# A change to a kernel

A Trainium2 kernel in raw Bass. Each change is traced through the code before it is run; then its result is given, and at the end why.

## The inputs

From the reference program:

~~~python
kernel_name = 'mk_seq_postln_d2_jaxref_r8_7e7147'
~~~

The reference program's inputs, by name, type and shape:

~~~text
L0_attn_x: float32 [4, 1024, 128]
L0_attn_w_qkv: float32 [128, 384]
L0_attn_w_out: float32 [128, 128]
L0_ffn_w1_w: float32 [512, 128]
L0_ffn_w1_s: float32 [512]
L0_ffn_w2_w: float32 [512, 128]
L0_ffn_w2_s: float32 [512]
L0_ffn_h1_w: float32 [512, 512]
L0_ffn_h1_s: float32 [512]
L0_ffn_h2_w: float32 [512, 512]
L0_ffn_h2_s: float32 [512]
L0_ffn_w3_w: float32 [128, 512]
L0_ffn_w3_s: float32 [128]
L1_attn_Wq: float32 [1024, 128]
L1_attn_Wk: float32 [256, 128]
L1_attn_Wv: float32 [256, 128]
L1_attn_Wo: float32 [128, 1024]
L1_ffn_W_gate: float32 [128, 8]
L1_ffn_W_in: float32 [8, 128, 512]
L1_ffn_b_in: float32 [8, 512]
L1_ffn_W_out: float32 [8, 512, 128]
L1_ffn_b_out: float32 [8, 128]
~~~

## The kernel

This version passes the check below. Parts that the changes do not touch are left out, as marked.

~~~python
import math
from contextlib import ExitStack
import numpy as np
import concourse.bass as bass
from concourse import mybir
F32 = mybir.dt.float32
BF16 = mybir.dt.bfloat16
U32 = mybir.dt.uint32
ALU = mybir.AluOpType
ACT = mybir.ActivationFunctionType
AX = mybir.AxisListType
P = 128
B, T, C = 4, 1024, 128
NT = B * T
# ... lines 15 to 18 left out
KT = T // P
QC = T // 512
# ... lines 21 to 57 left out
assert NS % NBANK == 0 and NS % NSLOT == 0 and NI % 2 == 0
CHAIN_SLOT = 7
EARLY = 3
PER_GROUP = [HALF_ITEM - EARLY, 3, 2, 2, 2, 2, 3]
assert HALF_GROUP <= CHAIN_SLOT < NG - 1 and sum(PER_GROUP) + EARLY == NI - 1
def max_work(g, first, before_last, last):
# ... lines 64 to 67 left out
    at = EARLY + sum(PER_GROUP[:g])
    return [(1, k) for k in range(0 if first and g == 0 else at, at + PER_GROUP[g])]
H1, KV1, D1 = 16, 4, 64
HALF = 64
NSTEP = 4
LATE = ["wo0", "w1", "w2", "h12", "w3", "s1", "s2", "sh1", "sh2", "s3", "wq", "wk", "wv", "wo1", "wo1s",
        "mask1", "qdec", "kdec", "bdec", "wgate", "b_in", "iota",
        "before", "token", "region", "upto", "multiples", "number"]
ARENA = 40128
NEAR = 36960
NE, TOPK = 8, 2
REGION = NT + P
# ... lines 80 to 88 stand in the diff
            return ctx.enter_context(nc.sbuf_tensor(name, shape, dt))
        def sem(name):
            return ctx.enter_context(nc.semaphore(name))
        banks = ctx.enter_context(nc.psum_tensor("banks", [P, 8, 512], F32))
        q_parts = nc.dram_tensor("q_parts", [NU, HQ, PARTS * D0, T], BF16, kind="Internal").ap()
        k_parts = nc.dram_tensor("k_parts", [NU, HQ, PARTS * D0, T], BF16, kind="Internal").ap()
        rows = nc.dram_tensor("rows", [NE * REGION + NE * P, ROW], F32, kind="Internal").ap()
        best = nc.dram_tensor("best", [TOPK * NT + 2 * NE * P, C], F32, kind="Internal").ap()
        att_t = nc.dram_tensor("att_t", [NU, HQ, D0, T], F32, kind="Internal").ap()
        att_s = nc.dram_tensor("att_s", [NU, HQ, D0, T], F32, kind="Internal").ap()
        ident = sb("ident", [P, P])
        identb = sb("identb", [P, P], BF16)
        mask_qk = sb("mask_qk", [P, P], BF16)
        mask_kq = sb("mask_kq", [P, P], BF16)
        wqkv = sb("wqkv", [P, 3 * C])
        late = {n: sb(n, list(a[n].shape)) for n in LATE}
        arena = sb("arena", [P, ARENA])
        def carve(memory, size):
            at = [0]
            def view(shape, dt=F32):
                n = int(np.prod(shape[1:]))
                words = n if dt == F32 else n // 2
                v = memory[:, at[0]:at[0] + words]
                at[0] += words
                assert at[0] <= size, at
                if dt != F32:
                    v = v.bitcast(dt)
                if len(shape) > 2:
                    names = " ".join("abcd"[:len(shape) - 1])
                    v = v.rearrange(f"p ({names}) -> p {names}", **dict(zip("abcd", shape[1:])))
                return v
            return view
        view = carve(arena[:, NEAR:ARENA], ARENA - NEAR)
# ... lines 122 to 131 left out
        both_rows = view([P, TOPK * B * ROW])
        ta = both_rows[:, 0:QC * 512].rearrange("p (a b) -> p a b", a=QC)
        x3_rows = both_rows.rearrange("p (a b c) -> p a b c", a=TOPK, b=B)
        view = carve(arena, NEAR)
# ... lines 136 to 139 left out
        sq = [view([P, HQ, T], BF16) for p in range(2)]
        sk = [view([P, HQ, T], BF16) for p in range(2)]
# ... lines 142 to 147 left out
        mrows = view([P, T], BF16)
# ... lines 149 to 169 left out
        s_hold = sem("s_hold")
# ... lines 171 to 199 left out
        def units(eng, unit):
            for u in range(2):
                unit(u, u % 2, u == 0, False, 0)
            with_loop(eng, 1, NU // 2 - 1, lambda i: [unit(2 * i + p, p, False, False, i) for p in range(2)])
            for u in range(NU - 2, NU):
                unit(u, u % 2, False, u == NU - 1, u // 2)
        def with_loop(eng, lo, hi, body):
            with eng.Fori(lo, hi) as i:
                body(i)
        view = carve(arena, NEAR)
# ... lines 210 to 227 left out
        x3 = x3_rows[:, 0, :, 0:C]
        res = view([P, B, P])
        gated = view([P, 2, 512])
        hid_both = view([P, 8 * 512])
        hid = [hid_both[:, 2048 * i:2048 * i + 2048].rearrange("p (k t) -> p k t", k=4) for i in range(2)]
        w_in = view([P, NE, 512 + C])
# ... lines 234 to 239 left out
        chosen = view([P, TOPK * B + 1, NE], BF16)
# ... lines 241 to 243 left out
        place = view([P, TOPK * B + 1, NE])
        own = view([P, TOPK * B, NE])
        slotf = view([P, TOPK * B])
        sent = view([P, TOPK * B]).bitcast(U32)
        idx8 = view([P, B, 8]).bitcast(U32)
        NITER = T // P + 2
        w_dn = late["h12"][:, :, :, :].rearrange("p i k m -> p (i k m)").rearrange("p (e m) -> p e m", e=NE)
        b_in = late["b_in"][:, :].rearrange("p (e m) -> p e m", e=NE)
        bias = gated[:, 0, 0:4 * C].rearrange("p (n c) -> p n c", n=4)
        reuse = carve(q_all.rearrange("p a b -> p (a b)"), 8 * 512)
        x_g, y_g = reuse([P, XG, ROW]), reuse([P, XG, C])
        x_gT, h_g = reuse([P, 4, P]), k_all
        mv_e, st_e = reuse([P, T // P, B, 2]), reuse([P, T // P, B, 8])
        var_e, rstd_e, less_e = (reuse([P, T // P, B]) for _ in range(3))
        reuse = carve(rot_ab, 4096)
        table = reuse([P, 2 * LATER + NE]).bitcast(U32)
        t_count, t_tiles, t_cum, t_delta = (reuse([P, NE]) for _ in range(4))
        t_start = reuse([P, NE + 1])
        t_cmp, t_sq, t_ge = reuse([P, NE, T * B // P]), reuse([P, NE, NE]), reuse([P, LATER, NE])
        t_expert, t_skip, t_row = (reuse([P, LATER]) for _ in range(3))
        STEPS_TAB = 21
        reuse = carve(arena[:, NEAR:NEAR + 1024], 1024)
        plan = reuse([P, 2 * AHEAD]).bitcast(U32)
        p_count, p_full, p_cum, p_taken, p_rest = (reuse([P, NE]) for _ in range(5))
        p_cmp, p_sq, p_ge = reuse([P, NE, T * B // P]), reuse([P, NE, NE]), reuse([P, AHEAD, NE])
        p_expert, p_skip, p_row = (reuse([P, AHEAD]) for _ in range(3))
        STEPS_PLAN = 19
        w_now = hid_both[:, 0:4 * 512].rearrange("p (k m) -> p k m", k=4)
        halves = [q_dec.rearrange("p a i b t -> p (a i b t)"), state.rearrange("p b i d -> p (b i d)"),
                  sm.rearrange("p a t -> p (a t)"), o_t.rearrange("p b i t -> p (b i t)")]
        def quarter(x, k):
            return x[:, 512 * k:512 * k + 512].rearrange("p (b t) -> p b t", b=B)
        parts = [(quarter(halves[k // 4], k % 4), quarter(halves[2 + k // 4], k % 4)) for k in range(T // P)]
        best_v = best[0:TOPK * NT, :].rearrange("(r b p h e) k -> r b h p e k", r=TOPK, b=B, p=P, h=2)
# ... lines 278 to 283 stand in the diff
        s_up, s_gelu = sem("s_up"), sem("s_gelu")
        s_down, s_y, s_bias = sem("s_down"), sem("s_y"), sem("s_bias")
        s_back = [sem(f"s_back{k}") for k in range(XG)]
        s_parts = [sem(f"s_parts{k}") for k in range(T // P)]
        s_d = sem("s_d")
        s_rstd4, s_norm = sem("s_rstd4"), sem("s_norm")
        s_out = sem("s_result")
        x_v = a["x"].rearrange("b (c p) k -> c p b k", p=P)
        out_v = out.rearrange("b (p h e) k -> b h p e k", p=P, h=2)
        att_v, sum_v = (x.rearrange("(b j) h d t -> (j h d) b t", b=B) for x in (att_t, att_s))
        lines = ["pe", "act", "dve", "pool", "attc", "xin", "rope", "swap0", "swap1", "swap2", "swap3", "scat"]
        s_line = {n: sem(f"s_{n}") for n in lines}
        s_off = sem("s_off")
        class Tape:
            def __init__(self, eng, me, it, live, before):
                self.eng, self.me, self.it, self.live, self.before = eng, me, it, live, before
                self.count = {n: 0 for n in lines}
                self.where = {}
                self.seen = {}
                self.null = 0
                self.held = []
                self.users = [{} for _ in range(8)]
                self.part = None
                self.tiles = None
                self.two = None
            def wait(self, need):
                name, ago = (need, 0) if isinstance(need, str) else need
                if ago:
                    if self.before is None:
                        return
                    line, k = self.before.where[name]
                    k -= self.before.count[line]
                else:
                    line, k = self.where[name]
                if self.seen.get(line, -10 ** 6) >= k:
                    return
                self.seen[line] = k
                unit = 1 if line in ("pe", "act", "dve", "pool") else 16
                per = self.before.count[line] if self.before else 0
                value = ((self.it - 2 * (line == "scat")) * per + k) * unit
                if isinstance(value, int) and value <= 0:
                    return
                self.eng.wait_ge(s_line[line], value)
                if self.me == "sp":
                    self.eng.sem_inc(s_hold, 1)
            def flush(self):
                if self.null:
                    per = self.before.count[self.me]
                    done = self.it * per + self.count[self.me] - self.null
                    if done > 0:
                        self.eng.wait_ge(s_line[self.me], done)
                    self.eng.sem_inc(s_line[self.me], self.null)
                    self.null = 0
            def do(self, who, name, needs, fn, line=None, apart=False):
                line = line or who
                unit = 1 if line == who else 16
                if self.me == who and self.eng is not None:
                    if self.part in self.live:
                        self.flush()
                        for n in needs:
                            self.wait(n)
                        if apart:
                            if who == "dve":
                                nc.vector.memset(spare, 0.0)
                            else:
                                self.eng.sem_inc(s_hold, 1)
                        fn().then_inc(s_line[line], unit)
                    elif line == who:
                        self.count[line] += 1
                        self.null += 1
                        self.where[name] = (line, self.count[line])
                        return
                    elif line != "scat":
                        self.eng.sem_inc(s_line[line], 16)
                self.count[line] += 1
                self.where[name] = (line, self.count[line])
# ... lines 360 to 394 left out
        def mms(pairs):
            for n, (dst, l, r) in enumerate(pairs):
                ins = nc.tensor.matmul(dst, l, r, start=(n == 0), stop=(n == len(pairs) - 1), skip_group_check=True)
            return ins
# ... lines 399 to 402 left out
        def layernorm(tp, tag, need, src, dst, dst_free, mid=None, share=1.0):
# ... lines 404 to 416 left out
        def turned(tp, tag, src, dst, dst_free, ago=0, halves=False):
# ... lines 418 to 425 left out
        def body(tp):
# ... lines 427 to 432 left out
            if tp.me == "dve" and tp.eng is not None and isinstance(it, int) and it == NITER - 2:
                planned = plan_table()
                tp.wait(("base", 1))
                tp.wait(("outproj", 1))
            def plan():
# ... lines 438 to 563 left out
            def scores1(n):
                for kp in range(2):
                    tp.do("pool", f"qdec{n}{kp}", [f"rot{4 * kp + 3}", f"attn{n - 2}" if n >= 2 else (f"attn{n + 2}", 1)],
# ... lines 567 to 570 left out
                        .to_broadcast([P, 4, 2, HALF]), ALU.mult))
                got = [tp.bank() for g in range(2)]
                def products():
                    for kp in range(2):
                        for g in range(2):
                            for i in range(2):
                                own = slice(64 * g, 64 * g + 64)
                                ins = nc.tensor.matmul(
# ... lines 579 to 581 left out
                                    start=True, stop=True, skip_group_check=True)
# ... lines 583 to 585 left out
                for g in range(2):
                    k, bk, fr = got[g]
                    tp.do("dve", f"masked{n}{g}", [f"scores{n}", prev, "swap3_2", "swap3_3"],
                          lambda: nc.vector.tensor_tensor(
                        sm[:, 2 * (n % 2) + g, :], bk, late["mask1"][:, 512 * g:512 * g + 512], ALU.mult))
                    tp.free(k, f"masked{n}{g}")
            def attend(n):
                pr, half = n % 2, n // 2
                got, grown = ([tp.bank() for i in range(2)] for j in range(2))
                assert grown[0][0] % 8 < 7
                def values():
                    for kp in range(2):
                        for i in range(2):
                            for g in range(2):
                                to, own = 64 * (g ^ i), slice(64 * i, 64 * i + 64)
                                ins = nc.tensor.matmul(
                                    got[i][1][to:to + 64, 256 * kp:256 * kp + 256], v_nat[own, n, 2 * kp + g, :],
                                    sm[own, 2 * (n % 2) + g, 256 * kp:256 * kp + 256],
                                    start=(kp == 0), stop=False, skip_group_check=True)
                    return ins
                tp.do("pe", f"pv{n}", [f"masked{n}1", f"vn{half}"] + got[0][2] + got[1][2], values, apart=True)
                def growth():
                    for kp in range(2):
                        for i in range(2):
                            for g in range(2):
                                own = slice(64 * i, 64 * i + 64)
                                ins = nc.tensor.matmul(
                                    grown[i][1][64 * g:64 * g + 64, 256 * kp:256 * kp + 256],
                                    k_nat[own, kp, n, 64 * g:64 * g + 64], v_dec[own, n % 2, kp, g, :],
                                    start=True, stop=True, skip_group_check=True)
                    return ins
                tp.do("pe", f"grow{n}", ["kn1", f"vdec{n}1"] + grown[0][2] + grown[1][2], growth, apart=True)
                def carried():
                    for blk in range(8):
                        for i in range(2):
                            for g in range(2):
                                to, own = 64 * (g ^ i), slice(64 * g, 64 * g + 64)
                                ins = nc.tensor.matmul(
                                    got[i][1][to:to + 64, HALF * blk:HALF * blk + HALF], state[own, 2 * pr + i, blk, :],
                                    q_dec[own, n % 2, blk, i, :], start=False, stop=True, skip_group_check=True)
# ... lines 626 to 628 left out
                for i in range(2):
                    k, bk, fr = got[i]
                    b = 2 * pr + i
                    tp.do("act", f"o{n}{i}", [f"attn{n}", (f"y{pr}", 1), "rotated3"], lambda: nc.scalar.copy(
                        o_t[:, b, :, HALF * half:HALF * half + HALF], bk.rearrange("p (i t) -> p i t", i=8)))
                    tp.free(k, f"o{n}{i}")
                both = banks[:, grown[0][0] % 8:grown[0][0] % 8 + 2, :]
                tp.do("dve", f"state{n}", [f"attn{n}", f"grow{n}"], lambda: last(nc.vector.scalar_tensor_tensor(
                    out=state[:, 2 * pr:2 * pr + 2, blk, :], in0=state[:, 2 * pr:2 * pr + 2, blk, :],
                    scalar=late["bdec"][:, blk:blk + 1], in1=both[:, :, D1 * blk:D1 * blk + D1],
                    op0=ALU.mult, op1=ALU.add) for blk in range(8)))
                for k, bk, fr in grown:
                    tp.free(k, f"state{n}")
            def project1(pr):
                k, bk, fr = tp.bank()
                tp.do("pe", f"y{pr}", [f"o{2 + pr}1"] + fr, lambda: last(mms(
                    [(bk[:, b * P:(b + 1) * P], o_t[:, 2 * pr + b, i, :], late["wo1s" if b else "wo1"][:, i, :])
                     for i in range(8)]) for b in range(2)))
                tp.do("dve", f"res3_{pr}", [f"y{pr}", ("norm2", 1)], lambda: nc.vector.tensor_tensor(
                    res[:, 2 * pr:2 * pr + 2, :], bk[:, 0:2 * P].rearrange("p (b c) -> p b c", b=2),
# ... lines 649 to 657 stand in the diff
            attend(1)
            scores1(3)
            scale_v(3)
            attend(2)
            attend(3)
            for n in range(3):
                plan()
            for new, old in (("scores_last", "scores3"), ("vdec_last", "vdec31"), ("qdec_last", "qdec31"),
                             ("attn_last", "pv3"), ("grow_last", "grow3"), ("kt_last", "kt1")):
# ... lines 667 to 672 stand in the diff
            tp.do("dve", "weighed", ["inverse", "att_in"], lambda: nc.vector.tensor_tensor(
                att_c, att_c, sum_c, ALU.mult))
            tp.part = "front"
            tile2(0)
            tp.part = "rear"
            project1(1)
            tp.part = "front"
            tile2(1)
            tp.part = "rear"
            if tp.tiles:
                tp.tiles.first_up()
            layernorm(tp, 3, "res3_1", res, x3, [("scatter7", 1)], lambda: slot(0, "sp", "pe", "act", "dve"),
                      share=0.5)
            slot(0, "y", "pool")
            slot(1, "sp", "pe", "act", "dve")
            for n in range(3):
                plan()
            tp.do("act", "x3_again", ["norm3", ("scatter7", 1)], lambda: nc.scalar.copy(x3_rows[:, 1, :, 0:C], x3))
# ... lines 691 to 695 left out
            tp.do("dve", "res1", ["outproj", "x_in"], lambda: nc.vector.tensor_tensor(
                x_in, bk.rearrange("p (b c) -> p b c", b=B), x_in, ALU.add))
            tp.free(k, "res1")
            layernorm(tp, 1, "res1", x_in, x_in, [])
            if tp.eng is not None and isinstance(it, int) and it == 0:
                prepare(tp.me)
            def choose():
# ... lines 703 to 706 left out
                tp.do("dve", "logit", ["gate"], lambda: nc.vector.tensor_scalar(
                    logit.rearrange("p b e -> p (b e)"), bk[:, 0:32], 2.0, None, ALU.mult))
# ... lines 709 to 713 left out
                tp.do("dve", "gap", ["top"], lambda: nc.vector.tensor_tensor(
                    expd, top8[:, :, 1], top8[:, :, 0], ALU.subtract))
                tp.do("pool", "exp", ["gap"], lambda: nc.gpsimd.tensor_tensor(
                    wgt[:, 1, :], euler[:, :], expd, ALU.pow))
                tp.do("dve", "indexf", ["index"], lambda: nc.vector.tensor_copy(idxf, idx8))
                tp.do("dve", "onehot", ["indexf", ("count", 1)], lambda: last(nc.vector.tensor_tensor(
# ... lines 720 to 722 left out
            def shares():
                tp.do("dve", "denom", ["exp"], lambda: nc.vector.tensor_scalar(
                    wgt[:, 0, :], wgt[:, 1, :], 1.0, None, ALU.add))
                tp.do("dve", "first", ["denom"], lambda: nc.vector.reciprocal(wgt[:, 0, :], wgt[:, 0, :]))
                tp.do("dve", "second", ["first"], lambda: nc.vector.tensor_tensor(
                    wgt[:, 1, :], wgt[:, 1, :], wgt[:, 0, :], ALU.mult))
            def route():
                k, bk, fr = tp.bank()
                def count():
                    flat = chosen.rearrange("p g e -> p (g e)")
                    n = (TOPK * B + 1) * NE
                    ins = nc.tensor.matmul(bk[:, 0:n], below, flat, start=True, stop=False, skip_group_check=True)
                    for g in range(1, TOPK * B + 1):
                        ins = nc.tensor.matmul(bk[:, NE * g:n], ones, flat[:, 0:n - NE * g], start=False,
                                               stop=(g == TOPK * B), skip_group_check=True)
                    return ins
                tp.do("pe", "count", ["onehot"] + fr, count)
                tp.do("dve", "place", ["count", ("base", 1)], lambda: nc.vector.tensor_tensor(
                    place, bk[:, 0:(TOPK * B + 1) * NE].rearrange("p (g e) -> p g e", e=NE),
                    base.rearrange("p (o e) -> p o e", o=1).to_broadcast([P, TOPK * B + 1, NE]), ALU.add))
                tp.free(k, "place")
                tp.do("dve", "own", ["place"], lambda: nc.vector.tensor_tensor(
                    own, place[:, 0:TOPK * B, :], chosen[:, 0:TOPK * B, :], ALU.mult))
                tp.do("dve", "base", ["place"], lambda: nc.vector.tensor_copy(base, place[:, TOPK * B, :]))
                tp.do("dve", "slotf", ["own"], lambda: nc.vector.tensor_reduce(slotf, own, AX.X, ALU.add))
# ... lines 748 to 762 left out
            slot(2, "sp", "pe", "dve", "y", "pool")
            choose()
            slot(3, "sp", "pe", "act", "dve", "y", "pool")
# ... lines 766 to 770 left out
            tp.do("pe", "down0", ["gelu2_3"] + fr, lambda: last(mms(
                [(bk[:, t * P:(t + 1) * P], hid[0][:, kk, t * P:(t + 1) * P], late["w3"][:, kk, :])
                 for kk in range(4)]) for t in range(B)))
            tp.do("dve", "res2", ["down0", "norm3"], lambda: nc.vector.tensor_tensor(
                res, bk.rearrange("p (b c) -> p b c", b=B), x1, ALU.add))
# ... lines 776 to 780 left out
            for g in range(TOPK * B):
                tp.do("pool", f"scatter{g}", ["slot", "weight", "x3_again"], lambda: nc.gpsimd.indirect_dma_start(
                    out=rows, out_offset=bass.IndirectOffsetOnAxis(sent[:, g:g + 1], 0),
                    in_=x3_rows[:, g // B, g % B, :], in_offset=None), line="scat", apart=(g == 0))
                slot(4 + g, "pool")
            tp.pad_banks()
        def prepare(me):
# ... lines 788 to 793 left out
                nc.vector.tensor_copy(below, late["before"][:, :]).then_inc(s_init, 1)
                nc.vector.tensor_copy(base, late["region"][:, :]).then_inc(s_init, 1)
            if me == "sp":
                nc.sync.dma_start(w_in[:, :, 0:512], a["w_in"].rearrange("e p m -> p e m")).then_inc(s_experts, 16)
                nc.sync.dma_start(w_in[:, :, 512:512 + C], a["b_dn"]).then_inc(s_experts, 16)
        def rear(e, me):
            left = {"pe": [(s_pv, NG * NU), (s_out0, 4), (s_cst, CST + 1)],
# ... lines 801 to 803 left out
                    "sp": [(s_late, 16 * len(LATE))]}
            for s, v in left[me]:
                e.wait_ge(s, v)
            e.sem_inc(s_off, 1)
            if me == "sp":
                for g in range(NE):
                    e.dma_start(rows[NE * REGION + g * P:NE * REGION + (g + 1) * P, :],
                                a["padding"][(NE + g) * P:(NE + g + 1) * P, :]).then_inc(s_pad, 16)
                e.wait_ge(s_ta, QC * NU)
                for h in range(HQ):
                    for to, at in ((att_t, 32 * h), (att_s, 32 * h + D0)):
                        e.dma_start(to[NU - 1, h, :, 512:T], ta[at:at + D0, 1, :]).then_inc(s_att_end, 16)
            e.wait_ge(s_off, 5)
            dry = Tape(None, me, 0, {"pre", "front", "rear"}, None)
            body(dry)
            def run(it, live, tiles=None):
                tp = Tape(e, me, it, live, dry)
                tp.tiles = tiles
                body(tp)
                tp.flush()
            run(0, set())
            run(1, {"pre", "front"})
            e.wait_ge(s_init, 16)
            for s, v in [(s_att_end, 1)] + [(s_att[q], NU - q) for q in range(QC)]:
                e.wait_ge(s, 16 * 2 * HQ * v)
            with e.Fori(2, NITER - 2) as it:
                run(it, {"pre", "front", "rear"})
            run(NITER - 2, {"front", "rear"})
            if me == "sp":
# ... lines 833 to 838 stand in the diff
            def __init__(self, e, me):
                self.e, self.me = e, me
                self.chain, self.fns = self.steps()
            def steps(self):
                e, me = self.e, self.me
                def at(j, row):
                    if j < AHEAD:
                        return plan[0:1, AHEAD * row + j:AHEAD * row + j + 1]
                    if j == AHEAD:
# ... lines 848 to 862 stand in the diff
                    e.wait_ge(s_xg[k], 16 * (J + 1))
                    wait(s_xt, XG * J + k - 1)
                    nc.tensor.transpose(banks[:, k % 2, 0:P], x_g[:, k, 0:C], ident[:, :]).then_inc(s_tp, 1)
                def up(J, k):
                    e.wait_ge(s_xt, XG * J + k + 1)
                    e.wait_ge(s_w1, XG * J + k + 1)
                    wait(s_gelu, XG * J + k - 1)
                    for m in range(4):
                        ins = nc.tensor.matmul(banks[:, 2 + k % 2, m * P:(m + 1) * P],
                                               w_now[:, k % 4, m * P:(m + 1) * P],
                                               x_gT[:, k % 4, :], start=True, stop=True, skip_group_check=True)
                    ins.then_inc(s_up, 1)
                def down(J, k):
                    x = expert_of(XG * J + k)
                    e.wait_ge(s_gelu, XG * J + k + 1)
                    wait(s_y, XG * J + k - 1)
                    mms([(banks[:, 4 + k % 2, 0:P], h_g[:, k % 2, m * P:(m + 1) * P],
                          w_dn[:, bass.ds(x, 1), m * P:(m + 1) * P].rearrange("p o m -> p (o m)"))
                         for m in range(4)]).then_inc(s_down, 1)
                def gelu(J, k):
                    x = expert_of(XG * J + k)
                    e.wait_ge(s_up, XG * J + k + 1)
                    wait(s_down, XG * J + k - 1)
                    for m in range(4):
                        ins = nc.scalar.activation(h_g[:, k % 2, m * P:(m + 1) * P], banks[:, 2 + k % 2, m * P:(m + 1) * P],
                                                   ACT.Gelu, bias=b_in[:, bass.ds(x, 1), m], scale=2.0)
# ... lines 889 to 897 stand in the diff
                        x_gT[:, k % 4, :], banks[:, k % 2, 0:P]).then_inc(s_xt, 1)
                def take_w(J, k):
                    x = expert_of(XG * J + k)
                    wait(s_up, XG * J + k - 3)
                    nc.vector.tensor_copy(w_now[:, k % 4, :], w_in[:, bass.ds(x, 1), 0:512].rearrange("p o m -> p (o m)"))\
                        .then_inc(s_w1, 1)
                    e.wait_ge(s_xg[k], 16 * (J + 1))
                    wait(s_y, XG * J + k - 3)
                    nc.vector.scalar_tensor_tensor(
                        out=bias[:, k % 4, :], in0=w_in[:, bass.ds(x, 1), 512:512 + C].rearrange("p o m -> p (o m)"),
                        scalar=x_g[:, k, C + 1:C + 2], in1=x_g[:, k, 0:C], op0=ALU.mult, op1=ALU.add).then_inc(s_bias, 1)
                def take_y(J, k):
                    e.wait_ge(s_down, XG * J + k + 1)
                    e.wait_ge(s_bias, XG * J + k + 1)
                    wait(s_back[k], 16 * J)
                    nc.vector.scalar_tensor_tensor(out=y_g[:, k, :], in0=banks[:, 4 + k % 2, 0:P],
                                                   scalar=x_g[:, k, C + 1:C + 2], in1=bias[:, k % 4, :],
                                                   op0=ALU.mult, op1=ALU.add).then_inc(s_y, 1)
                def back(J, k):
                    e.wait_ge(s_y, XG * J + k + 1)
                    e.sem_inc(s_hold, 1)
                    nc.gpsimd.indirect_dma_start(
                        out=best, out_offset=bass.IndirectOffsetOnAxis(x_g[:, k, C:C + 1].bitcast(U32), 0),
                        in_=y_g[:, k, :], in_offset=None).then_inc(s_back[k], 16)
                chain = {"sp": [(load, XG)], "pe": [(turn, 3), (up, 1), (down, 0)], "act": [(gelu, 0), (take_x, 3)],
# ... lines 923 to 928 stand in the diff
                e, me = self.e, self.me
                owed = tp.narrow()
                if me in ("sp", "act", "dve"):
                    tp.wait("scores3")
                    tp.wait("qdec31")
                if me in ("sp", "pe", "act", "dve"):
                    e.wait_ge(s_plan, STEPS_PLAN)
                if me in ("pe", "dve"):
                    e.wait_ge(s_experts, 48)
                if me == "sp":
                    e.wait_ge(s_line["scat"], 16 * TOPK * B * (NITER - 4))
                    for j in range(XG):
                        self.do("load", j)
                if me == "pe":
                    for n in owed:
                        tp.wait(n)
                    for j in range(3):
                        self.do("turn", j)
                if me == "act":
# ... lines 948 to 954 stand in the diff
                if self.me == "pe":
                    self.do("up", 0)
            def slot(self, j, who):
                me = self.me
# ... lines 959 to 988 stand in the diff
                    r = 0 if me == "sp" else 1
                    e.dma_start((one, two)[r], best_v[r, c // 2, c % 2]).then_inc(s_parts[c], 16)
                if me == "dve":
                    e.wait_ge(s_parts[c], 32)
                    nc.vector.tensor_tensor(one, one, two, ALU.add).then_inc(s_d, 1)
                    e.wait_ge(s_d, 4 * c + 1)
                    for t in range(4):
                        ins = nc.vector.bn_stats(st_e[:, c, t, 0:6], one[:, t, :])
                    ins.then_inc(s_d, 1)
                    e.wait_ge(s_d, 4 * c + 2)
                    for t in range(4):
# ... lines 1000 to 1002 left out
                    nc.vector.tensor_scalar(var_e[:, c, :], mv_e[:, c, :, 1], EPS, None, ALU.add).then_inc(s_d, 1)
                if me == "pool":
# ... lines 1005 to 1007 left out
                    nc.gpsimd.tensor_scalar(less_e[:, c, :], mv_e[:, c, :, 0], -1.0, None, ALU.mult)\
                        .then_inc(s_rstd4, 1)
                    e.wait_ge(s_rstd4, 3 * c + 2)
                    nc.gpsimd.tensor_tensor(less_e[:, c, :], less_e[:, c, :], rstd_e[:, c, :], ALU.mult)\
                        .then_inc(s_rstd4, 1)
            for c in range(NC):
                one, two = parts[c]
                if me == "act":
                    e.wait_ge(s_rstd4, 3 * c + 3)
                    for t in range(4):
                        ins = nc.scalar.activation(two[:, t, :], one[:, t, :], ACT.Identity,
                                                   bias=less_e[:, c, t:t + 1], scale=rstd_e[:, c, t:t + 1])
                    ins.then_inc(s_norm, 1)
                if me == "sp":
                    e.wait_ge(s_norm, c + 1)
                    e.dma_start(out_v[c // 2, c % 2], two).then_inc(s_out, 16)
            if me == "sp":
# ... lines 1025 to 1029 left out
        def plan_table():
            n = [0]
            def step(ins):
                ins.then_inc(s_plan, 1)
                n[0] += 1
            def ready():
                if n[0]:
                    nc.vector.wait_ge(s_plan, n[0])
# ... lines 1038 to 1042 left out
            step(v.tensor_scalar(p_count, p_count, 1.0 - P, None, ALU.add))
            yield
            ready()
            step(v.tensor_tensor(p_cmp, deep(p_count, T * B // P), wide(late["multiples"], NE), ALU.is_gt))
            yield
            ready()
            step(v.tensor_reduce(p_full, p_cmp, AX.X, ALU.add))
            yield
            ready()
            step(v.tensor_tensor(p_sq, late["upto"][:, :, :], wide(p_full, NE), ALU.mult))
            yield
            ready()
            step(v.tensor_reduce(p_cum, p_sq, AX.X, ALU.add))
            yield
            ready()
            step(v.tensor_tensor(p_ge, wide(p_cum, AHEAD), deep(late["number"][:, 0:AHEAD], NE), ALU.is_le))
            yield
            ready()
            step(v.tensor_reduce(p_expert, p_ge, AX.X, ALU.add))
            yield
            ready()
            step(v.tensor_tensor(p_ge, p_ge, wide(p_full, AHEAD), ALU.mult))
# ... lines 1065 to 1174 left out
        def _(e):
# ... lines 1176 to 1193 left out
            def stacks(u, p, half):
                cols = slice(512 * half, 512 * half + 512)
                n = PARTS * D0
                for r in range(PARTS):
                    turn = r * D0
# ... lines 1199 to 1258 left out
        def _(e):
# ... lines 1260 to 1281 left out
            def columns4(dst, lhs, rhs, start, stop):
                for c in range(0, P, 32):
                    ins = nc.tensor.matmul(dst[c:c + 32, :], lhs[:, c:c + 32], rhs, start=start, stop=stop,
                                           skip_group_check=True)
# ... lines 1286 to 1323 left out
            def times_v(u, p, g):
# ... lines 1325 to 1335 left out
                for rank in range(2):
                    for h in range(HQ):
                        mine = [(FIRST_STEP[g] + i, x) for i, st in enumerate(steps) for x in st if x[0] == h]
                        if rank < len(mine):
                            s, (_, kt, q0, n, at) = mine[rank]
                            lo = q0 - 512 * qc
                            last = g + 1 == NG or GROUPS[g + 1][0] != qc
                            done.append(nc.tensor.matmul(
                                pv_bank[32 * h:32 * h + 32, lo:lo + n], va[p][:, kt, h, :],
                                pe_[:, s % NSLOT, at:at + n], start=(g in (0, 3)), stop=last,
                                skip_group_check=True))
                done[-1].then_inc(s_pv, 1)
            first_o, first_x = (pair[i][:, 0, :].rearrange("p (b t) -> p b t", b=B) for i in range(2))
            def first_product(bs):
# ... lines 1350 to 1353 left out
                for b in bs:
                    ins = nc.tensor.matmul(first_o[:, b, :], att_c[:, b, :], late["wo0"][:, :], start=True, stop=True,
                                           skip_group_check=True)
# ... lines 1357 to 1370 left out
            def unit(u, p, first, last, i):
                for g in range(NG):
# ... lines 1373 to 1376 left out
                    def next_item():
                        ahead, k = items.pop(0)
# ... lines 1379 to 1401 left out
        def _(e):
# ... lines 1403 to 1408 left out
            def chunk(n):
                for w in range(2):
# ... lines 1411 to 1413 left out
                    nc.scalar.copy(qk3[n % 2][w][:, 0, :], proj_bank(n, w)).then_inc(s_q1, 1)
                if n >= 2:
                    take_v(n)
                for w in range(2):
                    e.wait_ge(s_r1, 2 * n + w + 1)
                    nc.scalar.copy(qk3[n % 2][w][:, 1, :], rest[n % 2][:, w, :]).then_inc(s_q2, 1)
# ... lines 1420 to 1437 left out
            def first_x1(lo, hi, done):
                e.wait_ge(s_out0, done)
                nc.scalar.copy(x1T[:, lo:hi, :].rearrange("p b t -> p (b t)"),
                               pair[1][:, 0, lo * P:hi * P]).then_inc(s_x1T0, 1)
            def take_out(u, qc):
# ... lines 1443 to 1445 left out
                nc.scalar.copy(ta[:, qc, :], pv_bank).then_inc(s_ta, 1)
# ... lines 1447 to 1451 left out
        def _(e):
# ... lines 1453 to 1487 left out
            def chain(u):
# ... lines 1489 to 1493 left out
                nc.vector.tensor_scalar(m3[:, :, :, 0], mm, -1.0, None, ALU.mult).then_inc(s_m, 1)
                e.wait_ge(s_m, 5 * u + 2)
                nc.vector.scalar_tensor_tensor(out=mr, in0=mm, scalar=-1.0, in1=m3[:, :, :, 0],
                                               op0=ALU.mult, op1=ALU.subtract).then_inc(s_m, 1)
# ... lines 1498 to 1501 left out
                e.sem_inc(s_m, 1)
            def rows(u):
# ... lines 1504 to 1528 left out
            nc.vector.tensor_tensor(late["w3"][:, :, :], late["w3"][:, :, :],
                                    late["s3"][:, :].rearrange("p (o c) -> p o c", o=1).to_broadcast([P, 4, C]),
                                    ALU.mult).then_inc(s_cst, 1)
            def first_norm(lo, hi, s_in, n):
# ... lines 1533 to 1536 left out
                nc.vector.tensor_tensor(att_c[:, bs, :], att_c[:, bs, :], sum_c[:, bs, :], ALU.mult).then_inc(s_ln0, 1)
                e.wait_ge(s_out0, 1 if lo == 0 else 3)
                nc.vector.tensor_tensor(x_in[:, bs, :], pair[0][:, 0, lo * P:hi * P].rearrange("p (b c) -> p b c", c=P),
                                        x_in[:, bs, :], ALU.add).then_inc(s_ln0, 1)
# ... lines 1541 to 1549 left out
                nc.vector.tensor_scalar(var[:, bs], mv[:, bs, 1], EPS, None, ALU.add).then_inc(s_ln0, 1)
                e.wait_ge(s_pow0, 1 if lo == 0 else 2)
# ... lines 1552 to 1559 left out
        def _(e):
# ... lines 1561 to 1595 left out
            def triangle(u, g):
# ... lines 1597 to 1600 left out
                e.sem_inc(s_hold, 1)
# ... lines 1602 to 1621 left out
            def first_pow(lo, hi, done):
                e.wait_ge(s_init, 10)
                e.wait_ge(s_ln0, done)
                nc.gpsimd.tensor_tensor(rstd[:, lo:hi], var[:, lo:hi], minus_half[:, lo:hi], ALU.pow).then_inc(s_pow0, 1)
            units(e, unit)
            rear(e, 'pool')
def layouts(x):
# ... lines 1629 to 1654 left out
    gap = t[None, :] - t[:, None]
# ... lines 1656 to 1695 left out
~~~

## The check

Each version is built for the chip and then run in the instruction-level simulator with its race detector on. The run must end, and the outputs must be finite and agree with the reference within bounds. A version can fail by a data race, a semaphore race, a deadlock, NaN or inf, wrong values, a read of memory that it has not written, or a refusal by the build. The simulator fills memory that was never written with NaN and refuses most reads of bytes that still belong to an earlier tile.

## Change 1, to the kernel above

~~~diff
--- before.py
+++ after.py
@@ -80,9 +80,10 @@
 NTILE = (TOPK * NT + NE * (P - 1)) // P
 ROW = C + 2
 XG = 12
-AHEAD = 36
+GAP = 6
+AHEAD = 40
 LATER = max(AHEAD, NTILE - AHEAD)
-assert AHEAD % XG == 0 and 8 + 2 * NE <= AHEAD - XG and P * AHEAD + NE * (P - 1) <= TOPK * B * P * (T // P - 2)
+assert 6 + 2 * NE <= AHEAD - GAP - XG and P * AHEAD + NE * (P - 1) <= TOPK * B * P * (T // P - 2)
 def program(nc, a, out):
     with ExitStack() as ctx:
         def sb(name, shape, dt=F32):
@@ -278,6 +279,14 @@
         s_experts = sem("s_experts")
         s_pad = sem("s_pad")
         s_tab, s_plan = sem("s_tab"), sem("s_plan")
+        near = carve(hid_both[:, 2048:4096], 2048)
+        gx, gh = near([P, GAP, ROW]), near([P, 2, 512])
+        gxT = gated[:, 1, :].rearrange("p (k c) -> p k c", k=4)
+        s_grows = sem("s_grows")
+        s_gw = [sem(f"s_gw{j}") for j in range(GAP)]
+        s_gt, s_gxt, s_gup = sem("s_gt"), sem("s_gxt"), sem("s_gup")
+        s_ggelu, s_gdown, s_gy = sem("s_ggelu"), sem("s_gdown"), sem("s_gy")
+        s_gback = sem("s_gback")
         s_xg = [sem(f"s_xg{k}") for k in range(XG)]
         s_w1 = sem("s_w1")
         s_tp, s_xt = sem("s_tp"), sem("s_xt")
@@ -649,9 +658,15 @@
                     x2[:, 2 * pr:2 * pr + 2, :], ALU.add))
                 tp.free(k, f"res3_{pr}")
             tp.skip_bank()
+            if tp.tiles:
+                tp.tiles.gap(tp)
             scores1(0)
             turn_k()
+            if tp.tiles:
+                tp.tiles.gap_results()
             scores1(1)
+            if tp.tiles and tp.me == "pe":
+                tp.eng.wait_ge(s_gy, GAP)
             attend(0)
             scores1(2)
             scale_v(2)
@@ -667,6 +682,7 @@
                 tp.where[new] = tp.where[old]
             project1(0)
             if tp.tiles:
+                tp.tiles.gap_back()
                 tp.tiles.begin(tp)
             tp.part = "pre"
             tp.do("dve", "inverse", ["sum_in"], lambda: nc.vector.reciprocal(sum_c, sum_c))
@@ -833,6 +849,11 @@
                 e.wait_ge(s_line["pe"], (NITER - 2) * dry.count["pe"] + dry.where["hid2_3"][1])
                 e.dma_start(w_dn, a["w_dn"].rearrange("e p m c -> p e (m c)")).then_inc(s_experts, 16)
             tiles = Tiles(e, me)
+            if me == "sp":
+                tiles.gap_rows()
+                e.wait_ge(s_line["pe"], (NITER - 2) * dry.count["pe"] + dry.where["down0"][1])
+                for j in range(4):
+                    tiles.gap_weights(j)
             run(NITER - 1, {"rear"}, tiles)
             experts(e, me, tiles)
         class Tiles:
@@ -848,15 +869,15 @@
                         e.wait_ge(s_tab, STEPS_TAB)
                     return table[0:1, LATER * row + j - AHEAD:LATER * row + j - AHEAD + 1]
                 def expert_of(j):
-                    return e.value_load(at(j, 0), min_val=0, max_val=NE - 1)
+                    return e.value_load(at(GAP + j, 0), min_val=0, max_val=NE - 1)
                 def wait(s, v):
                     if v > 0:
                         e.wait_ge(s, v)
                 def load(J, k):
-                    if XG * J + k == AHEAD:
+                    if GAP + XG * J + k == AHEAD:
                         e.wait_ge(s_line["scat"], 16 * TOPK * B * (NITER - 2))
                         e.wait_ge(s_pad, 16 * 2 * NE)
-                    r = e.value_load(at(XG * J + k, 1), min_val=0, max_val=NE * REGION + NE * P - P)
+                    r = e.value_load(at(GAP + XG * J + k, 1), min_val=0, max_val=NE * REGION + NE * P - P)
                     wait(s_back[k], 16 * J)
                     e.dma_start(x_g[:, k, :], rows[bass.ds(r, P), :]).then_inc(s_xg[k], 16)
                 def turn(J, k):
@@ -889,9 +910,9 @@
                     ins.then_inc(s_gelu, 1)
                 def take_x(J, k):
                     j = XG * J + k
-                    early = j < AHEAD
-                    if j == AHEAD:
-                        e.wait_ge(s_xt, AHEAD)
+                    early = j < AHEAD - GAP
+                    if j == AHEAD - GAP:
+                        e.wait_ge(s_xt, AHEAD - GAP)
                     e.wait_ge(s_tp, j + 1)
                     wait(s_up, j - 3)
                     (nc.scalar.copy if early else nc.vector.tensor_copy)(
@@ -923,6 +944,114 @@
                          "dve": [(take_x, 3), (take_w, 3), (take_y, 0)], "pool": [(back, 0)]}[me]
                 return chain, dict(load=load, turn=turn, up=up, down=down, gelu=gelu, take_x=take_x, take_w=take_w,
                                    take_y=take_y, back=back)
+            def gap_expert(self, j):
+                return self.e.value_load(plan[0:1, j:j + 1], min_val=0, max_val=NE - 1)
+            def gap_rows(self):
+                e = self.e
+                e.wait_ge(s_plan, STEPS_PLAN)
+                e.wait_ge(s_line["scat"], 16 * TOPK * B * (NITER - 4))
+                for j in range(GAP):
+                    r = e.value_load(plan[0:1, AHEAD + j:AHEAD + j + 1], min_val=0, max_val=NE * REGION + NE * P - P)
+                    e.dma_start(gx[:, j, :], rows[bass.ds(r, P), :]).then_inc(s_grows, 16)
+            def gap_weights(self, j):
+                e = self.e
+                x = self.gap_expert(j)
+                if j > 3:
+                    e.wait_ge(s_gup, j - 3)
+                e.dma_start(w_now[:, j % 4, :], a["w_in"][bass.ds(x, 1)].rearrange("e p m -> p (e m)"))\
+                    .then_inc(s_gw[j], 16)
+            def gap(self, tp):
+                e, me = self.e, self.me
+                n = len(tp.held)
+                names = [tp.held[n - 8 + i] for i in (0, 1, 2, 6, 7)]
+                turns, up0, up1, down1, down0 = (banks[:, (n + i) % 8, :] for i in (0, 1, 2, 6, 7))
+                turns = turns.rearrange("p (k t) -> p k t", k=4)
+                ups = (up0, up1)
+                def turn(j):
+                    if j == 0:
+                        e.wait_ge(s_grows, 16 * GAP)
+                        for name in names[0]:
+                            tp.wait(name)
+                    if j >= 4:
+                        e.wait_ge(s_gxt, j - 3)
+                    nc.tensor.transpose(turns[:, j % 4, :], gx[:, j, 0:C], ident[:, :]).then_inc(s_gt, 1)
+                def up(j):
+                    if j < 2:
+                        for name in names[1 + j]:
+                            tp.wait(name)
+                    else:
+                        e.wait_ge(s_ggelu, j - 1)
+                    e.wait_ge(s_gxt, j + 1)
+                    e.wait_ge(s_gw[j], 16)
+                    for m in range(4):
+                        ins = nc.tensor.matmul(ups[j % 2][:, m * P:(m + 1) * P], w_now[:, j % 4, m * P:(m + 1) * P],
+                                               gxT[:, j % 4, :], start=True, stop=True, skip_group_check=True)
+                    ins.then_inc(s_gup, 1)
+                def down(j):
+                    if j == 0:
+                        e.wait_ge(s_experts, 48)
+                    if j in (0, 4):
+                        for name in names[4 if j == 0 else 3]:
+                            tp.wait(name)
+                    x = self.gap_expert(j)
+                    e.wait_ge(s_ggelu, j + 1)
+                    mms([(self.gap_down(j), gh[:, j % 2, m * P:(m + 1) * P],
+                          w_dn[:, bass.ds(x, 1), m * P:(m + 1) * P].rearrange("p o m -> p (o m)")) for m in range(4)]
+                        + [(self.gap_down(j), ident[:, :],
+                            w_in[:, bass.ds(x, 1), 512:512 + C].rearrange("p o m -> p (o m)"))]).then_inc(s_gdown, 1)
+                def take_x(j):
+                    e.wait_ge(s_gt, j + 1)
+                    if j >= 4:
+                        e.wait_ge(s_gup, j - 3)
+                    nc.scalar.copy(gxT[:, j % 4, :], turns[:, j % 4, :]).then_inc(s_gxt, 1)
+                def gelu(j):
+                    x = self.gap_expert(j)
+                    e.wait_ge(s_gup, j + 1)
+                    if j >= 2:
+                        e.wait_ge(s_gdown, j - 1)
+                    for m in range(4):
+                        ins = nc.scalar.activation(gh[:, j % 2, m * P:(m + 1) * P], ups[j % 2][:, m * P:(m + 1) * P],
+                                                   ACT.Gelu, bias=b_in[:, bass.ds(x, 1), m], scale=2.0)
+                    ins.then_inc(s_ggelu, 1)
+                self.downs = (down0, down1)
+                if me in ("pe", "act"):
+                    e.wait_ge(s_plan, STEPS_PLAN)
+                if me == "sp":
+                    for j in range(4, GAP):
+                        self.gap_weights(j)
+                if me == "pe":
+                    for j in range(3):
+                        turn(j)
+                    up(0)
+                    for j in range(GAP):
+                        if j + 3 < GAP:
+                            turn(j + 3)
+                        if j + 1 < GAP:
+                            up(j + 1)
+                        down(j)
+                if me == "act":
+                    for j in range(3):
+                        take_x(j)
+                    for j in range(GAP):
+                        gelu(j)
+                        if j + 3 < GAP:
+                            take_x(j + 3)
+            def gap_down(self, j):
+                return self.downs[j // 4][:, P * (j % 4):P * (j % 4) + P]
+            def gap_results(self):
+                if self.me == "dve":
+                    for j in range(GAP):
+                        self.e.wait_ge(s_gdown, j + 1)
+                        nc.vector.scalar_tensor_tensor(out=gx[:, j, 0:C], in0=self.gap_down(j), scalar=gx[:, j, C + 1:C + 2],
+                                                       in1=gx[:, j, 0:C], op0=ALU.mult, op1=ALU.add).then_inc(s_gy, 1)
+            def gap_back(self):
+                if self.me == "pool":
+                    for j in range(GAP):
+                        self.e.wait_ge(s_gy, j + 1)
+                        self.e.sem_inc(s_hold, 1)
+                        nc.gpsimd.indirect_dma_start(
+                            out=best, out_offset=bass.IndirectOffsetOnAxis(gx[:, j, C:C + 1].bitcast(U32), 0),
+                            in_=gx[:, j, 0:C], in_offset=None).then_inc(s_gback, 16)
             def do(self, name, j):
                 self.fns[name](*divmod(j, XG))
             def begin(self, tp):
@@ -948,7 +1077,7 @@
                     for j in range(3):
                         self.do("take_x", j)
                 if me == "dve":
-                    tp.wait(("mul3", 1))
+                    e.wait_ge(s_gup, GAP)
                     for j in range(3):
                         self.do("take_w", j)
             def first_up(self):
@@ -959,30 +1088,31 @@
                 if me not in who and not (me == "dve" and "y" in who):
                     return
                 for fn, ahead in self.chain:
-                    if j + ahead >= NTILE:
+                    if j + ahead >= NTILE - GAP:
                         continue
-                    if fn == self.fns["take_x"] and (me == "act") != (j + ahead < AHEAD):
+                    if fn == self.fns["take_x"] and (me == "act") != (j + ahead < AHEAD - GAP):
                         continue
                     last = me == "dve" and ahead == 0
                     if ("y" in who if last else me in who):
                         fn(*divmod(j + ahead, XG))
         def experts(e, me, tiles):
             table_parts = tile_table() if me == "dve" else iter(())
-            for j in range(4, NTILE):
+            for j in range(4, NTILE - GAP):
                 tiles.slot(j, ("sp", "pe", "act", "dve", "y", "pool")[:5 if j < 4 + TOPK * B else 6])
                 if j > 4:
                     next(table_parts, None)
                     next(table_parts, None)
-                if me == "sp" and j in range(8, 8 + 2 * NE, 2):
-                    if j == 8:
+                if me == "sp" and j in range(6, 6 + 2 * NE, 2):
+                    if j == 6:
                         e.wait_ge(s_tab, 1)
-                    g = j // 2 - 4
+                    g = j // 2 - 3
                     r = e.value_load(table[0:1, 2 * LATER + g:2 * LATER + g + 1], min_val=0, max_val=NE * REGION - P)
                     e.dma_start(rows[bass.ds(r, P), :], a["padding"][g * P:(g + 1) * P, :]).then_inc(s_pad, 16)
             NC = 2 * B
             if me in ("sp", "act"):
                 for k in range(XG):
-                    e.wait_ge(s_back[k], 16 * len(range(k, NTILE, XG)))
+                    e.wait_ge(s_back[k], 16 * len(range(k, NTILE - GAP, XG)))
+                e.wait_ge(s_gback, 16 * GAP)
             for c in range(NC):
                 one, two = parts[c]
                 if me in ("sp", "act"):
~~~

### Trace

1. The hunks in order:
   - Constants: `GAP = 6`, `AHEAD` 36 to 40, new assert.
   - New names: `gx`, `gh` in `hid_both[:, 2048:4096]`, `gxT` in `gated[:, 1, :]`, and semaphores `s_grows`, `s_gw[6]`, `s_gt`, `s_gxt`, `s_gup`, `s_ggelu`, `s_gdown`, `s_gy`, `s_gback`.
   - Body calls: `gap` before `scores1(0)`, `gap_results` before `scores1(1)`, a PE wait before `attend(0)`, `gap_back` before `begin`.
   - SP: six row loads and four weight loads before the last `run`.
   - `Tiles`: plan index shifted by `GAP`; the `take_x` hand-over moves to 34.
   - New methods use five PSUM banks at offsets 0, 1, 2, 6 and 7 from `n`.
   - `begin`: DVE waits on `s_gup` in place of `mul3`.
   - Slots and `experts`: bound `NTILE - GAP`, padding from j = 6, final wait on `s_gback`.

2. Constants. `NTILE = (8192 + 1016) // 128 = 71`, so `LATER = max(40, 31) = 40`. The assert asks 6 + 16 = 22 <= 40 - 6 - 12 = 22, which holds, and 5120 + 1016 = 6136 <= 6144, which holds. The plan carve is 80 + 40 + 256 + 64 + 320 + 120 = 880 words of 1024. The table carve is 88 + 32 + 9 + 256 + 64 + 320 + 120 = 889 of 4096. `near` is 780 + 1024 = 1804 of 2048. The width of `late["number"]` is made in omitted lines and stays open.

3. Can the SP loads overwrite live hidden data? SP waits for `dry.where["hid2_3"]` before the `w_dn` load, and `gap_rows()` follows that wait. `down0` reads only `hid[0]`; `hid[1]` appears to feed `hid2`, whose lines are left out. The weight DMAs write `w_now`, which is `hid[0]`, and SP waits for `down0`, its printed reader, first. On those lines both are ordered.

4. Rows and semaphores. `gap_rows` waits `s_plan` and 16·8·6 = 768 on `scat`. The next iteration's `x3_again` waits for `("scatter7", 1)`, so the six groups are complete at 768 and later increments cannot fill in. `s_grows` and `s_gback` are shared by six DMAs each but waited only at 96, the total. `s_gw` has one semaphore per tile. No partial count is trusted.

5. Weight slots. Tiles 4 and 5 refill slots 0 and 1 after `s_gup` reaches 1 and 2, hence after `up(0)` and `up(1)` read them. In `begin`, DVE waits `s_gup` 6, then `take_w` overwrites slots 0 to 2; every gap read is done. Was the removed `mul3` wait needed for `bias` in `gated[:, 0]`? `s_gup` 6 implies rows loaded, hence `hid2_3` and `down0` done. The lines of `mul3` are left out, but a gated product feeding `hid2` would precede both.

6. Arithmetic. `down` forms h·w plus `ident` times the `b_dn` slice, and `gap_results` computes psum·weight + x. The old tiles compute psum·weight + (b_dn·weight + x). These are equal. The groups packed in one bank are opened one after another, so a later `start` clears only the bits of finished groups. All operands are fp32 and within 512 columns.

7. PE and ACT order in the gap. PE issues turn 0, 1, 2, up 0, then turn 3, up 1, down 0. ACT issues take_x 0, 1, 2, then gelu 0, take_x 3. `up(2)` waits `s_ggelu` 1; `gelu(2)` waits `s_gdown` 1; `turn(4)` waits `s_gxt` 1; `turn(5)` waits 2. At the end, `down(5)` waits `s_ggelu` 6. Each need is produced earlier in the other queue, so no cycle appears. `names` depends on the omitted `bank` and `free`; the concatenations `+ fr` suggest lists.

8. The down banks. Can DVE read while PE writes the next column block? Before `gap_results`, DVE runs `masked0*`, which needs `scores0`, and PE issues that after the whole gap. PE matmuls complete in order, as the Trainium skill's tensor engine page states, so all six down groups are finished when DVE reads. PE then waits `s_gy` 6 before `attend(0)`. If `turn_k` takes two banks, `scores1(1)` ends at offset 5, short of 6 and 7. That closes on the visible lines, apart from the omitted `turn_k`.

9. The turns bank. All of `turns` is one bank, `banks[:, n % 8, :]`, cut into four 128-column slots. `turn(0)` increments `s_gt` to 1. ACT's `take_x(0)` waits only `e.wait_ge(s_gt, j + 1)`, that is 1, then reads columns 0:128. PE meanwhile issues `turn(1)` and `turn(2)` into columns 128:384 of the same bank, all partitions. Their only guard is `if j >= 4`, so they wait for nothing from ACT.

10. Does anything else order `turn(1)` with `take_x(0)`? `up(0)`, which waits `s_gxt` 1, stands after all three turns. ACT has no wait on a later turn. `turn(3)` follows `up(0)` but may overlap `take_x(1)`. `turn(4)` waits `s_gxt` 1 only by its guard, and `up(1)` before it adds `s_gxt` 2; `take_x(2)` may still be running. The bytes differ, but the bank and quadrants are the same. The Trainium skill's PSUM page says a TensorE write and a ScalarE read in one bank and quadrant at once collide even at disjoint columns. The old `turn` alternates `k % 2` banks and waits `s_xt` for k - 1 copies, so it does not meet this.

11. Does the end of the gap leave that bank safe? `up(5)` waited `s_gxt` 6, so `scores1(0)` finds the copies finished. Only the overlap inside the gap remains.

12. Expert slots. Slots stop at j = 64, plan index 70. `load` reaches index 40 at j = 34, issued in slot 22, after the pads at j = 6 to 20, as the assert demands. `take_x` goes to DVE at 34 after `s_xt` 34, and the bank parity of 34 is even as before. The pad lines wait `s_tab` 1, produced by DVE at j = 5. Final counts use `range(k, 65, 12)` and `s_gback` 96 before `best` is read.

13. Weighing. Addresses, counts and lifetimes close on the printed lines. The one unclosed access is ACT reading the `turns` bank while PE writes its next slots, with no order either way. It would be met first in the gap, on the second transpose. A check that compares only bytes would let it by, which makes the forecast uncertain; a PSUM bank conflict is the likeliest failure.

Verdict before the run: it fails with a data race (chance of passing: 45 in 100).

### Result

The version failed with a data race.

~~~text
PsumBankConflict: PSUM bank conflict (core 0): Activation READ(banks) and the earlier PE WRITE(banks) both use PSUM bank 2, partitions 0-31, and nothing orders them: the earlier instruction is PE instruction #11762 and engine Activation is only synchronized with PE instructions through #11760.
Prior Instruction I-13627 :  PE Matmult out=[dt.float32@banks_set+1280:[[4096, 128], [1, 128]]] in=[dt.float32@ident_set:[[128, 128], [1, 128]], dt.float32@arena_set+29316:[[40128, 128], [1, 128]]] start_tensor_calc=True stop_tensor_calc=True is_transpose=True tile_size=(128, 128) tile_position=(0, 0)  update:S[s_gt]++1
Current Instruction I-18830 : ACT TensorCopy wait:S[s_gt]>=1 out=[dt.float32@arena_set+26496:[[40128, 128], [1, 128]]] in=[dt.float32@banks_set+1024:[[4096, 128], [1, 128]]]  update:S[s_gxt]++1
~~~

## Trying a fix

Steps 9 and 10 found it. Bank 2 starts at 1024: the ACT read there is `take_x(0)`; the PE write at 1280 (column 256) is `turn(2)`, #11762, while `s_gt` covers only #11760. Each `turn(j)` must await all `j` earlier copies.

~~~diff
--- before.py
+++ after.py
@@ -973,6 +973,6 @@
                         for name in names[0]:
                             tp.wait(name)
-                    if j >= 4:
-                        e.wait_ge(s_gxt, j - 3)
+                    if j > 0:
+                        e.wait_ge(s_gxt, j)
                     nc.tensor.transpose(turns[:, j % 4, :], gx[:, j, 0:C], ident[:, :]).then_inc(s_gt, 1)
                 def up(j):
~~~

Now `turn(j)` starts only after `take_x(j - 1)`, so reads and writes of the turns bank alternate. No cycle appears: `turn(3)` needs copies 0 to 2; `turn(4)` follows `down(0)`, and `take_x(3)` needs only `gelu(0)` and `turn(3)`. The `ups` banks already wait on `s_ggelu`; the down banks are read after `scores0`. What the first stop may have hidden is the removed `mul3` wait or banks taken by left-out `turn_k`. Chance of passing: 77 in 100.

The patched version passed the check.

The pass confirms that making each `turn(j)` wait for `s_gxt` at `j` removes the conflict and brings no deadlock. It was not run on a chip. The patch is a cure: writes and copies of that bank now alternate. "Each `turn(j)` must await" is too strong: transposes may run together if the first copy waits for them all. The patch gives up that run of transposes and their overlap with copies.

## Why change 1 failed

The deciding rule is that of the Trainium skill's PSUM page: order is owed per bank and quadrant, not per byte. A chip that met the overlap would raise `PSUM_COLLISION` and mostly give the reader wrong data. Before the change, alternating banks let one transpose run beside the copy of the previous tile. Packing the six gap tiles into one bank took that freedom away, while the new guard protected only the reuse of a column slot.

The trace in hindsight. The forecast was right, and steps 9 and 10 decided it. Four statements are false. Step 5: rows loaded does not imply `down0` done, because `gap_rows()` stands before SP's wait for `down0`; the weight loads stand after it, and `s_gup` 6 needs those, so the conclusion holds. Step 10: "`take_x(2)` may still be running" at `turn(4)`. `down(0)` precedes `turn(4)` and waits `s_ggelu` 1, and `gelu(0)` stands after `take_x(2)` in ACT's strict FIFO; the copy that could still be open there is `take_x(3)`. Step 13: "on the second transpose"; the message names the third, though the second was as little ordered. Step 13 again: "Addresses, counts and lifetimes close on the printed lines"; step 2 left the width of `late["number"]` open, and step 8 left `turn_k` open. The result settles whether the checker goes by bank or by bytes for this PE write and ACT read in PSUM: by bank. Steps 2, 3, 5, 7 and 8 leaned on left-out lines (`late["number"]`, `hid2`, `mul3`, `bank`, `turn_k`), and step 12 on unseen `tile_table` steps; the patched version's pass supports them.

To carry over. When several PE outputs are packed into column slots of one PSUM bank and another engine drains them, check that each drain is ordered with every PE write to that bank in the same 32-partition quadrant: either the drain waits for the write, or the write waits for the drain. Disjoint columns are no protection. The same holds between any two of TensorE, ScalarE and VectorE, two reads included.
